# A change to a kernel

A Trainium2 kernel in raw Bass. Each change is traced through the code before it is run; then its result is given, and at the end why.

## The inputs

From the reference program:

~~~python
kernel_name = 'mk_xattn_ffn_d1_seqx_r8_ce7f29'
~~~

The reference program's inputs, by name, type and shape:

~~~text
x: float32 [8, 256, 128]
ctx_1024: float32 [8, 256, 128]
L0_xattn_Wq: float32 [128, 128]
L0_xattn_Wk: float32 [128, 128]
L0_xattn_Wv: float32 [128, 128]
L0_xattn_Wo: float32 [128, 128]
L0_xattn_bq: float32 [128]
L0_xattn_bk: float32 [128]
L0_xattn_bv: float32 [128]
L0_xattn_bo: float32 [128]
L0_ffn_shared_up: float32 [2, 64, 128]
L0_ffn_shared_down: float32 [2, 128, 64]
L0_ffn_routed_up: float32 [16, 64, 128]
L0_ffn_routed_down: float32 [16, 128, 64]
L0_ffn_router_w: float32 [16, 128]
~~~

## The kernel

This version passes the check below. Parts that the changes do not touch are left out, as marked.

~~~python
from contextlib import ExitStack
import numpy as np
import concourse.bass as bass
from concourse import mybir
F32 = mybir.dt.float32
F32R = mybir.dt.float32r
BF16 = mybir.dt.bfloat16
U32 = mybir.dt.uint32
ALU = mybir.AluOpType
ACT = mybir.ActivationFunctionType
AX = mybir.AxisListType.X
P = 128
BANK = 512
class Turn:
    def __init__(self, at, first, batches):
        self.at, self.first, self.batches = at, first, batches
    def batch(self, lag):
        c = self.at - lag
        return None if isinstance(c, int) and not 0 <= c < self.batches else c
    def side(self, lag):
        return (self.first - lag) % 2
def count(n):
    return max(n, 0) if isinstance(n, int) else n
def xattn_moe_kernel(nc, x, ctx_t, wq_t, wk_t, wv_t, wo_t, bq, bk, bv, bo, sup_t, rup_t, sdown, rdown, router_t,
                     ident, ident_bf, future, spread, expert_no, head_rows, out):
    NB, S, E = x.shape
    T = NB * S
    H, DH = 16, 8
    QB = S // P
    G, J = 4, 4
    UNITS = 12
    NR, TOPK = router_t.shape[1], 4
    NCH = (sup_t.shape[1] + rup_t.shape[1]) // P
    NTT = T // P
    NCT = T // BANK
    PAIRS = ((0, 3), (0, 4), (0, 5), (1, 3), (1, 4), (2, 3))
    MROWS, MROW0 = 2, 96
    VW = 32
    VSTEP = VW // DH
    LAST_LAG = 4
    X_PARTS = ((0, 2), (2, 4), (4, 8), (8, 12), (12, 16))
    QK_TICK = 1
    x_v = x.rearrange("b (t p) e -> p (b t) e", p=P)
    out_v = out.rearrange("b (t p) e -> p (b t) e", p=P)
    with ExitStack() as stack:
        def sb(name, shape, dt):
            return stack.enter_context(nc.sbuf_tensor("sb_" + name, shape, dt))
        def sem(name):
            return stack.enter_context(nc.semaphore("s_" + name))
        psum = stack.enter_context(nc.psum_tensor("psum", [P, 8, BANK], F32))
        BANK_M, MB, BANK_S, SB, BANK_PV, BANK_A, BANK_B = 0, 3, 3, 2, 5, 6, 7
        id_f = sb("id_f", [P, P], F32)
# ... lines 53 to 75 left out
        x2 = sb("x2", [P, NTT, E], F32)
# ... lines 77 to 121 left out
        UP_BANKS, NF = 3, 4
        DOWN_LAG = 3
        gel = [probs[2 * (n // 3)][:, BANK * (n % 3):BANK * (n % 3) + BANK] for n in range(NF + 1)]
        hid = [probs[2 * (n // 3) + 1][:, BANK * (n % 3):BANK * (n % 3) + BANK] for n in range(NF + 1)]
        buf = [k % NF for k in range(NCH - 1)] + [NF]
        hid_h = [sb(f"hid_h{n}", [P, BANK], F32R) for n in range(NF + 1)]
        hid_l = [sb(f"hid_l{n}", [P, BANK], F32R) for n in range(NF + 1)]
        y_t = o_raw[:, 0:2, :].rearrange("p g q -> p (g q)")
        y = o_raw[:, 2:4, :].rearrange("p g (a e) -> p (g a) e", e=E)
        x_in = [sem(f"x_in{q}") for q in range(len(X_PARTS))]
        id_in, w_in, c_in, ff_in = sem("id_in"), sem("w_in"), sem("c_in"), sem("ff_in")
        mask_in = sem("mask_in")
        zero_set, half_set, ones_set, ones_in, v_ones_set = (sem("zero_set"), sem("half_set"), sem("ones_set"),
# ... lines 135 to 139 left out
        pads_set = sem("pads_set")
        w_hi, w_lo, spr_set = sem("w_hi"), sem("w_lo"), sem("spr_set")
        ctx_in = [sem(f"ctx_in{s}") for s in range(2)]
        qk_ps, qk_hi, qk_less = sem("qk_ps"), sem("qk_hi"), sem("qk_less")
        qk_mid, qk_lo = sem("qk_mid"), sem("qk_lo")
        op_in = [sem(f"op_in{h}") for h in range(2)]
        v_ps, v_read = sem("v_ps"), sem("v_read")
        m_ps, m_max = sem("m_ps"), sem("m_max")
        m_split, mt_ps, mt_read = sem("m_split"), sem("mt_ps"), sem("mt_read")
        m_in = [sem(f"m_in{h}") for h in range(2)]
        s_ps, s_exp, s_mask = sem("s_ps"), sem("s_exp"), sem("s_mask")
        pv_ps, pv_read = sem("pv_ps"), sem("pv_read")
        num_in, den_in, rden_in = sem("num_in"), sem("den_in"), sem("rden_in")
        den_inv, rden_ps, att_done, o_ps, x2_done = sem("den_inv"), sem("rden_ps"), sem("att_done"), sem("o_ps"), sem("x2_done")
        stats2, rstd2, xn2_done = sem("stats2"), sem("rstd2"), sem("xn2_done")
        xn2t_ps, xn2t_read, xh_done, xl_done = sem("xn2t_ps"), sem("xn2t_read"), sem("xh_done"), sem("xl_done")
        r_ps, r_exp, r_step = sem("r_ps"), sem("r_exp"), sem("r_step")
        g_step, g_last = sem("g_step"), sem("g_last")
        gt_ps, gt_read = sem("gt_ps"), sem("gt_read")
        u_ps, gate_ps, u_gelu, hid_done = sem("u_ps"), sem("gate_ps"), sem("u_gelu"), sem("hid_done")
        hid_hi, hid_lo, d_ps, d_read, y_ps, y_done = (sem("hid_hi"), sem("hid_lo"), sem("d_ps"), sem("d_read"),
                                                      sem("y_ps"), sem("y_done"))
        out_done, unused = sem("out_done"), sem("unused")
        RSTEPS = 11
        block = stack.enter_context(nc.Block())
        def attention(turn_of):
            for i in range(NB + LAST_LAG):
                turn_of(Turn(i, i, NB))
        early_units = ((8, 9, 10), (0, 1, 2, 3, 4, 6, 8, 9, 10), tuple(range(UNITS)))
        early = {at: m for m, at in enumerate([(NB + 1 + i, t) for i, units in enumerate(early_units) for t in units])}
        def early_chunk(turn, t):
            m = early.get((turn.at, t)) if isinstance(turn.at, int) else None
            return None if m is None else divmod(m, NCH)
        def late(turn, t):
            return t + 2 if turn.at >= NB + 2 else t
        def last_scores(turn):
            return isinstance(turn.at, int) and turn.at == NB + 1
        def exp_units(turn, t):
            return [n for n in (2 * t, 2 * t + 1) if n < UNITS] if last_scores(turn) else [t]
        def sums(turn, t):
            c2, c3 = turn.batch(2), turn.batch(3)
            if last_scores(turn):
                steps = {1: [(c3, 3)], 3: [(c2, 0)], 4: [(c2, 1)], 6: [(c2, 2)], 7: [(c2, 3)]}
            elif isinstance(turn.at, int) and turn.at > NB + 1:
                steps = {}
            else:
                steps = {1: [(c3, 3)], 5: [(c2, 0)], 8: [(c2, 1)], 11: [(c2, 2)]}
            return [(c, g) for c, g in steps.get(t, []) if c is not None]
        def sums_read(turn, t):
            c2, c3 = turn.batch(2), turn.batch(3)
            if last_scores(turn):
                steps = {1: [(c3, 1)], 5: [(c2, 0)], 8: [(c2, 1)]}
            elif isinstance(turn.at, int) and turn.at > NB + 1:
                steps = {}
            else:
                steps = {1: [(c3, 1)], 9: [(c2, 0)]}
            return [(c, n) for c, n in steps.get(t, []) if c is not None]
        def pairs(queue, side, half, *which):
            heads = slice(half * H // 2, (half + 1) * H // 2)
            rows = slice(half * P // 2, (half + 1) * P // 2)
            for n in which:
                a, b = PAIRS[n]
                row = n // 2 + 64 * (n % 2)
                queue.dma_start(qk_op[side][row:row + 32:4, heads, :, :], qk2[side][rows, a:b + 1:b - a, :])\
                    .then_inc(op_in[half], 16)
        def weight_piece(turn, t, unit):
            at = UNITS * (turn.at - 3) + t - 3
            if not 0 <= at < 2 * UNITS or at % 3 != unit:
                return None
            w = NCH * P // 4
            return at // UNITS, slice(w * (at % UNITS // 3), w * (at % UNITS // 3) + w)
        def projection(turn, t, unit):
            if isinstance(turn.at, int) and turn.at < 2:
                return {(0, unit): Turn(0, 0, NB), (0, UNITS - 1): Turn(1, 1, NB)}.get((turn.at, t))
            return turn if t == unit and turn.batch(0) is not None else None
# ... lines 215 to 221 left out
        def bank_free(turn, bank, step):
            order = users[bank]
            at = [u[0] for u in order].index(step)
            for back in range(1, 3 * len(order)):
                name, lag, reader, per, which = order[(at - back) % len(order)]
                c = Turn(turn.at - (0 if back <= at else 1 + (back - at - 1) // len(order)), 0, NB).batch(lag)
                if c is not None:
                    return reader, count(per * c + which)
            return None
        @block.sync
        def _(sp):
            def load_x(q):
                tiles = slice(*X_PARTS[q])
                sp.dma_start(x2[:, tiles, :], x_v[:, tiles, :]).then_inc(x_in[q], 16)
            def load_ctx(c):
                sp.wait_ge(v_ps, count(c - 2))
                sp.dma_start(ctx3[c % 3][:, :], ctx_t[:, c * S:(c + 1) * S]).then_inc(ctx_in[c % 2], 16)
            load_x(0)
            sp.dma_start(id_f[:, :], ident).then_inc(id_in, 16)
            def operands(c, side, half):
                if c < 2:
                    sp.wait_ge(zeros_set[side], 2)
                if c == 1:
                    sp.wait_ge(m_ps, 1)
                sp.wait_ge(s_ps, count(UNITS * (c - 2) + UNITS // 2 * (half + 1)))
                sp.wait_ge(qk_hi, 2 * c + 2)
                pairs(sp, side, half, 0)
                sp.wait_ge(qk_mid, c + 1)
                pairs(sp, side, half, 1, 3, 4)
                sp.wait_ge(qk_lo, c + 1)
                pairs(sp, side, half, 2, 5)
            def maxima(c, side, half):
                heads = slice(half * H // 2, (half + 1) * H // 2)
                sp.wait_ge(mt_read, count(2 * c + 1 + half))
                sp.dma_start(q_op[side][MROW0:MROW0 + MROWS, heads, :], m_t[half][:, :]).then_inc(m_in[half], 16)
            def turn_of(turn):
# ... lines 258 to 288 left out
                if c is not None:
                    sp.wait_ge(den_inv, count(c + 1))
                    sp.wait_ge(rden_ps, count(c))
                    sp.dma_start(rden_h[0:H, :], rden[:, :]).then_inc(rden_in, 16)
                c = turn.batch(0)
                if c is not None:
                    operands(c, turn.side(0), 0)
                c = turn.batch(1)
                if c is not None:
                    maxima(c, turn.side(1), 0)
                if turn.at == 2:
                    for dst, src in ((up_f[:, 0:P], sup_t), (up_f[:, P:NCH * P], rup_t), (dn_f[:, 0:E], sdown),
                                     (dn_f[:, E:NCH * E].rearrange("p (c h) -> p c h", h=E), rdown), (spr_b[:, :, :], spread)):
                        sp.dma_start(dst, src).then_inc(ff_in, 16)
            attention(turn_of)
            with sp.Fori(0, NCT) as n:
                sp.wait_ge(y_done, n + 2)
                sp.dma_start(out_v[:, bass.ds(n * (BANK // P), BANK // P), :], y).then_inc(out_done, 16)
            sp.wait_ge(out_done, 16 * (NCT + 1))
        @block.gpsimd
        def _(pool):
            nc.gpsimd.memset(zero[:, :], 0.0).then_inc(zero_set, 1)
            nc.gpsimd.memset(halfs[:, :], -0.5).then_inc(half_set, 1)
            def rstd_1(q):
                tiles = slice(*X_PARTS[q])
                pool.wait_ge(stats1, 2 * tiles.stop)
                nc.gpsimd.tensor_scalar(var1[:, tiles], mv1[:, tiles, 1], 1e-5, None, ALU.add).then_inc(rstd1, 1)
                pool.wait_ge(rstd1, 2 * q + 1)
                nc.gpsimd.tensor_tensor(rs1[:, tiles], var1[:, tiles], halfs[:, tiles], ALU.pow).then_inc(rstd1, 1)
            def lo_part(dst, full, high, n=slice(None)):
                return nc.gpsimd.tensor_tensor(dst[:, n], full[:, n], high[:, n].bitcast(F32), ALU.subtract)
            def select(c, t):
                g, u = divmod(t, 3)
                pool.wait_ge(s_exp, count(UNITS * c + t + 1))
                if u < 2:
                    v = probs[g][:, u * BANK:(u + 1) * BANK].rearrange("p (j q) -> p j q", j=2)[:, :, 0:P]
                else:
                    v = probs[g][:, J * S:J * S + J * P].rearrange("p (j q) -> p j q", j=J)
                nc.gpsimd.affine_select(out=v, in_=v, compare_op=ALU.is_ge, fill=0.0, base=0,
                                        pattern=[[0, v.shape[1]], [1, P]], channel_multiplier=-1).then_inc(s_mask, 1)
            def add_bo(q):
                tiles = slice(4 * q, 4 * q + 4)
                pool.wait_ge(xn_done, 4 * q + 4)
                pool.wait_ge(bo_done, 1)
                nc.gpsimd.tensor_tensor(x2[:, tiles, :], x2[:, tiles, :],
                                        bo_sb[:, :].unsqueeze(1).to_broadcast([P, 4, E]), ALU.add).then_inc(resid, 1)
            def project(turn):
                c = turn.batch(0)
                qk = qk2[turn.side(0)]
                pool.wait_ge(qk_mid, count(c + 1))
                nc.gpsimd.tensor_tensor(qk[:, 2:6:3, :], qk_res[:, :, :], qk[:, 1:5:3, :], ALU.subtract).then_inc(qk_lo, 1)
            def split_gates(c):
                pool.wait_ge(r_step, RSTEPS * (c + 1))
                nc.gpsimd.tensor_copy(g_parts[:, :, 0, :], gate[:, :, :]).then_inc(g_step, 1)
                pool.wait_ge(g_step, c + 1)
                nc.gpsimd.tensor_tensor(g_parts[:, :, 1, :], gate[:, :, :], g_parts[:, :, 0, :].bitcast(F32), ALU.subtract)\
                    .then_inc(g_last, 1)
            def turn_of(turn):
                for t in range(UNITS):
                    c = turn.batch(4)
                    if t == 0 and c is not None:
                        pool.wait_ge(stats2, count(4 * c + 4))
                        nc.gpsimd.tensor_scalar(var2[:, :], mv2[:, :, 1], 1e-5, None, ALU.add).then_inc(rstd2, 1)
                        pool.wait_ge(rstd2, count(2 * c + 1))
                        nc.gpsimd.tensor_tensor(rs2[:, :], var2[:, :], halfs[:, 0:QB], ALU.pow).then_inc(rstd2, 1)
# ... lines 354 to 362 left out
                    if piece is not None:
                        which, cols = piece
                        pool.wait_ge(w_hi, 4 * which + cols.stop // (NCH * P // 4))
                        lo_part((up_l, dn_l)[which], (up_f, dn_f)[which], (up_h, dn_h)[which], cols).then_inc(w_lo, 1)
                    if (turn.at, t) in ((2, 2), (2, 5), (2, 8), (3, 8)):
                        add_bo(((2, 2), (2, 5), (2, 8), (3, 8)).index((turn.at, t)))
# ... lines 369 to 376 left out
                    if t == late(turn, 6) and c is not None:
                        pool.wait_ge(xh_done, count(c + 1))
                        nc.gpsimd.tensor_tensor(xl[:, bass.ds(c * S, S)], xn2_t[:, :],
                                                xh[:, bass.ds(c * S, S)].bitcast(F32), ALU.subtract).then_inc(xl_done, 1)
                if not isinstance(turn.at, int):
                    return
# ... lines 383 to 405 left out
        def _(act):
# ... lines 407 to 414 left out
            def gelu(n, k):
                at = n * NCH + k
                act.wait_ge(u_ps, at + 1)
                act.wait_ge(hid_done, count(at - NF + 1))
                nc.scalar.activation(gel[buf[k]], psum[:, k % UP_BANKS, :], ACT.Gelu).then_inc(u_gelu, 1)
            def high(n, k):
                at = n * NCH + k
                act.wait_ge(hid_done, at + 1)
                act.wait_ge(d_ps, count(at - NF + 1))
                nc.scalar.copy(hid_h[buf[k]][:, :], hid[buf[k]]).then_inc(hid_hi, 1)
            def read_d(n):
                act.wait_ge(d_ps, (n + 1) * NCH)
                act.wait_ge(y_ps, n + 1)
                nc.scalar.copy(y_t, psum[:, 5, :]).then_inc(d_read, 1)
            def chunk(n, k, first):
                gelu(n, k)
                if k > 0:
                    high(n, k - 1)
                elif not first:
                    high(n - 1, NCH - 1)
                if k == DOWN_LAG - 1 and not first:
                    read_d(n - 1)
            def read_gates(c):
                act.wait_ge(gt_ps, c + 1)
                nc.scalar.copy(gate_t[:, c * S:(c + 1) * S], psum[:, BANK_A, 0:S]).then_inc(gt_read, 1)
            def read_xn(q):
                act.wait_ge(xnt_ps, q + 1)
                a, b = X_PARTS[q]
                nc.scalar.copy(xn_t[:, P * a:P * b], psum[:, xn_bank[q], 0:P * (b - a)]).then_inc(xnt_read, 1)
            def read_pv(c, n):
                act.wait_ge(pv_ps, count(G * c + 2 * n + 2))
                act.wait_ge(num_in, count(16 * c))
                act.wait_ge(den_in, count(16 * c))
                nc.scalar.copy(o_raw[:, 2 * n:2 * n + 2, :].rearrange("p g q -> p (g q)"), psum[:, BANK_PV, :])\
                    .then_inc(pv_read, 1)
            def read_maxima(c, half):
                act.wait_ge(mt_ps, count(2 * c + 1 + half))
                act.wait_ge(m_in[half], count(16 * c))
                nc.scalar.copy(m_t[half][:, :], psum[0:MROWS * H // 2, BANK_B, 0:S // 2].bitcast(BF16)).then_inc(mt_read, 1)
            def project(turn):
                c = turn.batch(0)
                act.wait_ge(qk_ps, count(c + 1))
                for half in range(2):
                    act.wait_ge(op_in[half], count(96 * (c - 1)))
                if isinstance(c, int) and c == 0:
                    act.wait_ge(w_in, 64)
                for n, bias in enumerate((bq_sb, bk_sb)):
                    nc.scalar.activation(qk2[turn.side(0)][:, 3 * n, :], psum[:, BANK_A, S * n:S * n + S], ACT.Identity,
                                         bias=bias[:, :]).then_inc(qk_hi, 1)
            def turn_of(turn):
                for t in range(UNITS):
                    c = turn.batch(2)
                    for n in exp_units(turn, t) if c is not None else []:
                        g, u = divmod(n, 3)
                        act.wait_ge(s_ps, count(UNITS * c + n + 1))
                        nc.scalar.activation(probs[g][:, u * BANK:(u + 1) * BANK], psum[:, BANK_S + n % SB, :], ACT.Exp,
                                             scale=float(DH) ** -0.5).then_inc(s_exp, 1)
# ... lines 472 to 474 left out
                    if piece is not None:
                        which, cols = piece
                        act.wait_ge(ff_in, 16 * 5)
                        nc.scalar.copy((up_h, dn_h)[which][:, cols], (up_f, dn_f)[which][:, cols]).then_inc(w_hi, 1)
                    if turn.at == 5 and t in (2, 4, 7, 9):
                        if t == 2:
                            act.wait_ge(pads_set, 3)
                        cols = slice(2 * (2, 4, 7, 9).index(t), 2 * (2, 4, 7, 9).index(t) + 2)
                        nc.scalar.copy(spr[0:2 * NR, P * cols.start:P * cols.stop],
                                       spr_b[0:2 * NR, cols, :].rearrange("p c e -> p (c e)")).then_inc(spr_set, 1)
                    for c, n in sums_read(turn, t):
                        read_pv(c, n)
# ... lines 487 to 490 left out
                    if t == late(turn, 3) and c is not None:
                        act.wait_ge(xn2t_ps, count(c + 1))
                        nc.scalar.copy(xn2_t[:, :], psum[:, BANK_B, 0:S]).then_inc(xn2t_read, 1)
                        nc.scalar.copy(xh[:, bass.ds(c * S, S)], psum[:, BANK_B, 0:S]).then_inc(xh_done, 1)
                    c = turn.batch(1)
                    if t == 7 and c is not None:
                        read_maxima(c, 0)
                    c = turn.batch(4)
                    if t == late(turn, 7) and c is not None:
                        act.wait_ge(r_step, count(RSTEPS * c + 5))
                        nc.scalar.activation(ex[:, :, :], lgm[:, :, :], ACT.Exp).then_inc(r_exp, 1)
                    c = turn.batch(1)
                    if t == 10 and c is not None:
                        act.wait_ge(v_ps, count(c + 1))
                        act.wait_ge(pv_ps, count(G * (c - 1)))
                        if isinstance(c, int) and c < 2:
                            act.wait_ge(v_ones_set, 2)
                        nc.scalar.copy(v_op[turn.side(1)][:, :, :, 0:VW:VSTEP],
                                       psum[:, BANK_A, 0:QB * P].rearrange("p (a h d) -> p a h d", a=QB, h=H)).then_inc(v_read, 1)
                    c = turn.batch(4)
                    if t == 11 and c is not None and turn.at < NB + 2:
                        read_gates(c)
                    if (turn.at, t) == (NB + 3, 2):
                        read_gates(NB - 2)
                    if isinstance(turn.at, int) and (turn.at, t) in xn_units:
                        read_xn(xn_units[turn.at, t])
                    if (turn.at, t) == (0, 9):
                        act.wait_ge(zeros_set[0], 2)
                        act.wait_ge(qk_hi, 2)
                        pairs(act, 0, 1, 0)
                    at = early_chunk(turn, t)
                    if at == (1, 0):
                        act.wait_ge(num_in, 16 * NB)
                        act.wait_ge(den_in, 16 * NB)
                    if at is not None:
                        chunk(*at, at[0] == 0)
                if turn.at == 0:
                    act.wait_ge(qk_mid, 1)
                    pairs(act, 0, 1, 1, 3, 4)
                    act.wait_ge(qk_lo, 1)
                    pairs(act, 0, 1, 2, 5)
            read_xn(0)
            attention(turn_of)
            for m in range(len(early), NCT * NCH):
                chunk(*divmod(m, NCH), False)
                if divmod(m, NCH) == (NCT - 2, NCH - 2):
                    read_gates(NB - 1)
            high(NCT - 1, NCH - 1)
            read_d(NCT - 1)
        @block.vector
        def _(dve):
            def gated(n, k):
                at = n * NCH + k
                dve.wait_ge(u_gelu, at + 1)
                dve.wait_ge(hid_lo, count(at - NF + 1))
                if k == 0:
                    nc.vector.tensor_copy(hid[buf[k]], gel[buf[k]]).then_inc(hid_done, 1)
                else:
                    dve.wait_ge(gate_ps, (NCH - 1) * n + k)
                    nc.vector.tensor_tensor(hid[buf[k]], gel[buf[k]], psum[:, 3 + k % 2, :], ALU.mult)\
                        .then_inc(hid_done, 1)
            def low(n, k):
                at = n * NCH + k
                dve.wait_ge(hid_hi, at + 1)
                dve.wait_ge(d_ps, count(at - NF + 1))
                nc.vector.tensor_tensor(hid_l[buf[k]][:, :], hid[buf[k]], hid_h[buf[k]][:, :].bitcast(F32),
                                        ALU.subtract).then_inc(hid_lo, 1)
            def finish(n):
                dve.wait_ge(y_ps, n + 2)
                dve.wait_ge(out_done, 16 * (n + 1))
                nc.vector.tensor_tensor(y, psum[:, BANK_B, :].rearrange("p (a e) -> p a e", e=E),
                                        x2[:, bass.ds(n * (BANK // P), BANK // P), :], ALU.add).then_inc(y_done, 1)
            def chunk(n, k, first):
                gated(n, k)
                if k > 0:
                    low(n, k - 1)
                elif not first:
                    low(n - 1, NCH - 1)
                if (n, k) == (2, 0):
                    finish(0)
                if k == DOWN_LAG + 1 and n > 1:
                    finish(n - 1)
            def stats_1(q):
                tiles = range(*X_PARTS[q])
                dve.wait_ge(x_in[q], 16)
                for a in tiles:
                    nc.vector.bn_stats(st1[:, a, :], x2[:, a, :]).then_inc(stats1, 1)
                for n, a in enumerate(tiles):
                    dve.wait_ge(stats1, 2 * tiles[0] + n + 1)
                    nc.vector.bn_aggr(mv1[:, a, :], st1[:, a, :]).then_inc(stats1, 1)
                dve.wait_ge(stats1, 2 * tiles[-1] + 2)
            def apply_1(q):
                dve.wait_ge(rstd1, 2 * q + 2)
                for a in range(*X_PARTS[q]):
                    nc.vector.tensor_scalar(xn[:, a, :], x2[:, a, :], mv1[:, a, 0:1], rs1[:, a:a + 1],
                                            ALU.subtract, ALU.mult).then_inc(xn_done, 1)
            def split_maxima(c, side, half):
                heads = slice(half * H // 2, (half + 1) * H // 2)
                m = mx[side][:, :, heads]
                high, low = (m_parts[half][:, :, n, :] for n in range(2))
                if c == 0:
                    dve.wait_ge(pads_set, 2)
                dve.wait_ge(m_max, count(UNITS * c + UNITS // 2 * (half + 1)))
                dve.wait_ge(mt_ps, count(2 * c - 1 + half))
                nc.vector.tensor_scalar(high, m, -1.0, None, ALU.mult).then_inc(m_split, 1)
                dve.wait_ge(m_split, count(4 * c + 2 * half + 1))
                nc.vector.scalar_tensor_tensor(low, m, -1.0, high, ALU.mult, ALU.subtract).then_inc(m_split, 1)
            def choose(c, t):
                def after(n):
                    dve.wait_ge(r_step, count(RSTEPS * c + n))
# ... lines 601 to 615 left out
                if t == 8:
                    after(6)
                    nc.vector.tensor_reduce(chosen[:, :, :], is_top[:, :, :, :], AX, ALU.add).then_inc(r_step, 1)
                    dve.wait_ge(r_exp, count(c + 1))
                    nc.vector.tensor_reduce(exs[:, :], ex[:, :, :], AX, ALU.add).then_inc(r_step, 1)
                if t == 9:
                    after(8)
# ... lines 623 to 627 left out
            def project(turn):
                c = turn.batch(0)
                qk = qk2[turn.side(0)]
                dve.wait_ge(qk_lo, count(c))
                dve.wait_ge(qk_hi, count(2 * c + 2))
                for n, bias in enumerate((bq_sb, bk_sb)):
                    nc.vector.scalar_tensor_tensor(qk_res[:, n, :], psum[:, BANK_A, S * n:S * n + S], bias[:, :],
                                                   qk[:, 3 * n, :], ALU.add, ALU.subtract).then_inc(qk_less, 1)
                dve.wait_ge(qk_less, count(2 * c + 2))
                nc.vector.tensor_copy(qk[:, 1:5:3, :], qk_res[:, :, :]).then_inc(qk_mid, 1)
            def turn_of(turn):
                for t in range(UNITS):
                    c = turn.batch(1)
                    if c is not None:
                        g, u = divmod(t, 3)
                        dve.wait_ge(m_ps, count(UNITS * c + t + 1))
                        if u < 2:
                            src = psum[:, BANK_M + t % MB, :].rearrange("p (j k) -> p j k", j=2)
                            dst = mx[turn.side(1)][:, 1, J * g + 2 * u:J * g + 2 * u + 2]
                        else:
                            src = psum[:, BANK_M + t % MB, :].rearrange("p (j k) -> p j k", j=J)
                            dst = mx[turn.side(1)][:, 0, J * g:J * g + J]
                        nc.vector.tensor_reduce(dst, src, AX, ALU.max).then_inc(m_max, 1)
                        if t in (5, 11):
                            split_maxima(c, turn.side(1), t // 6)
# ... lines 653 to 675 left out
                    if t == 9 and c is not None:
                        dve.wait_ge(rden_ps, count(c + 1))
                        dve.wait_ge(num_in, count(16 * (c + 1)))
                        dve.wait_ge(o_ps, count(c))
                        nc.vector.tensor_tensor(att[:, :], psum[:, BANK_B, 0:S], num[:, :], ALU.mult).then_inc(att_done, 1)
                    c = turn.batch(3)
                    if t == 11 and c is not None:
                        dve.wait_ge(o_ps, count(c + 1))
                        dve.wait_ge(resid, c // 2 + 1)
                        rows = x2[:, bass.ds(c * QB, QB), :]
                        nc.vector.tensor_tensor(rows, psum[:, BANK_B, 0:QB * P].rearrange("p (a e) -> p a e", a=QB), rows,
                                                ALU.add).then_inc(x2_done, 1)
                        dve.wait_ge(x2_done, count(c + 1))
                        dve.wait_ge(rstd2, count(2 * c))
                        for a in range(QB):
                            nc.vector.bn_stats(st2[:, a, :], x2[:, bass.ds(c * QB + a, 1), :].rearrange("p a e -> p (a e)"))\
                                .then_inc(stats2, 1)
                        for a in range(QB):
# ... lines 694 to 701 left out
                        chunk(*at, at[0] == 0)
                if turn.at == 0:
                    stats_1(3)
                if turn.at == 1:
                    dve.wait_ge(bv_ps, 1)
                    nc.vector.tensor_tensor(bo_sb[:, :], bo_sb[:, :], psum[:, BANK_S, 0:E], ALU.add).then_inc(bo_done, 1)
            for side in range(2):
                nc.vector.memset(v_op[side][:, :, :, :], 1.0).then_inc(v_ones_set, 1)
            for q in range(2):
                stats_1(q)
                apply_1(q)
            attention(turn_of)
            for m in range(len(early), NCT * NCH):
                chunk(*divmod(m, NCH), False)
            low(NCT - 1, NCH - 1)
            finish(NCT - 1)
        @block.tensor
        def _(pe):
            mm = nc.tensor.matmul
            def wait_bank(turn, bank, step):
                got = bank_free(turn, bank, step)
                if got is not None:
                    pe.wait_ge(*got)
            def up(n, k):
                at = n * NCH + k
                cols = bass.ds(n * BANK, BANK)
                w = slice(P * k, P * k + P)
                pe.wait_ge(u_gelu, count(at - UP_BANKS + 1))
                mm(psum[:, k % UP_BANKS, :], up_h[:, w], xh[:, cols], start=True, stop=False)
                mm(psum[:, k % UP_BANKS, :], up_h[:, w], xl[:, cols], start=False, stop=False)
                mm(psum[:, k % UP_BANKS, :], up_l[:, w], xh[:, cols], start=False, stop=True).then_inc(u_ps, 1)
                if k > 0:
                    pe.wait_ge(hid_done, count(at - 1) if isinstance(at, int) else at - 1)
                    mm(psum[:, 3 + k % 2, :], spr[:, P * (k - 1):P * k], gate_t[:, cols], start=True, stop=True).then_inc(gate_ps, 1)
            def down(n, k):
                at = n * NCH + k
                w = slice(E * k, E * k + E)
                if k == 0:
                    pe.wait_ge(d_read, n)
                pe.wait_ge(hid_hi, at + 1)
                mm(psum[:, 5, :], dn_h[:, w], hid_h[buf[k]][:, :], start=(k == 0), stop=False)
                mm(psum[:, 5, :], dn_l[:, w], hid_h[buf[k]][:, :], start=False, stop=False)
                pe.wait_ge(hid_lo, at + 1)
                mm(psum[:, 5, :], dn_h[:, w], hid_l[buf[k]][:, :], start=False, stop=(k == NCH - 1)).then_inc(d_ps, 1)
            def transpose_y(n):
                pe.wait_ge(d_read, n + 1)
                pe.wait_ge(y_done, n + 1)
                for a in range(BANK // P):
                    last = nc.tensor.transpose(psum[:, BANK_B, P * a:P * a + P], y_t[:, P * a:P * a + P], id_f[:, :])
                last.then_inc(y_ps, 1)
            def chunk(n, k, first):
                up(n, k)
                if k >= DOWN_LAG:
                    down(n, k - DOWN_LAG)
                elif not first:
                    down(n - 1, NCH - DOWN_LAG + k)
                if n > 0 and k == (NCH - 1 if n == 1 else DOWN_LAG):
                    transpose_y(n - 1)
            def transpose_xn(q):
                a, b = X_PARTS[q]
                pe.wait_ge(xn_done, b)
                if q == 2:
                    pe.wait_ge(xnt_read, q - 1)
                if q > 2:
                    pe.wait_ge(mt_read, 2 * (q - 2))
                for n in range(b - a):
                    last = nc.tensor.transpose(psum[:, xn_bank[q], P * n:P * n + P], xn[:, a + n, :], id_f[:, :])
                last.then_inc(xnt_ps, 1)
            def max_unit(c, side, t):
                g, u = divmod(t, 3)
                if t % 6 == 0:
                    pe.wait_ge(op_in[t // 6], count(96 * (c + 1)))
                pe.wait_ge(m_max, count(UNITS * c + t - MB + 1))
                bank = psum[:, BANK_M + t % MB, :]
                if u < 2:
# ... lines 777 to 780 left out
                    for n, h in enumerate(heads):
                        last = mm(v[:, n, :], q_op[side][0:MROW0, h, P:2 * P], k_op[side][0:MROW0, h, :], start=False,
                                  stop=(n == 1), skip_group_check=True)
                else:
# ... lines 785 to 787 left out
                    for n in range(J):
                        last = mm(v[:, n, :], q_op[side][0:MROW0, J * g + n, 0:P], k_op[side][0:MROW0, J * g + n, 0:P],
                                  start=False, stop=(n == J - 1), skip_group_check=True)
                last.then_inc(m_ps, 1)
            def exp_unit(c, side, t):
                g, u = divmod(t, 3)
                if t % 6 == 0:
                    pe.wait_ge(m_in[t // 6], count(16 * (c + 1)))
                pe.wait_ge(s_exp, count(UNITS * c + t - SB + 1))
                if (c, t) == (0, 0):
                    pe.wait_ge(bo_done, 1)
                bank = psum[:, BANK_S + t % SB, :]
                if u < 2:
                    for n in range(2):
                        h = J * g + 2 * u + n
                        last = mm(bank[:, S * n:S * n + S], k_op[side][:, h, 0:P], q_op[side][:, h, :], start=True, stop=True)
                else:
                    for n in range(J):
                        h = J * g + n
                        last = mm(bank[:, P * n:P * n + P], k_op[side][:, h, P:2 * P], q_op[side][:, h, P:2 * P],
                                  start=True, stop=True)
                last.then_inc(s_ps, 1)
            def pv(c, side, g):
                pe.wait_ge(s_mask, count(UNITS * c + 3 * g + 3))
                if g == 0:
                    pe.wait_ge(v_read, count(c + 1))
                if g % 2 == 0:
                    pe.wait_ge(pv_read, count(2 * c + g // 2))
                col = S * (g % 2)
                bank = psum[:, BANK_PV, :]
                for j in range(J):
                    mm(bank[32 * j:32 * j + 32, col:col + S], v_op[side][:, 0, J * g + j, :],
                       probs[g][:, S * j:S * j + S], start=True, stop=False)
                for j in range(J):
                    last = mm(bank[32 * j:32 * j + 32, col + P:col + S], v_op[side][:, 1, J * g + j, :],
                              probs[g][:, J * S + P * j:J * S + P * j + P], start=False, stop=True)
                last.then_inc(pv_ps, 1)
            def transpose_maxima(turn, c, half):
                pe.wait_ge(m_split, count(4 * c + 2 * half + 2))
                if half == 0 and turn.at in (2, 3):
                    pe.wait_ge(xnt_read, turn.at + 2)
                wait_bank(turn, BANK_B, f"max{half}")
                bank = psum[:, BANK_B, :].bitcast(BF16)
                for a in range(QB):
                    last = nc.tensor.transpose(bank[:, P * a:P * a + P],
                                               m_parts[half][:, a, :, :].rearrange("p m h -> p (m h)"), id_b[:, :])
                last.then_inc(mt_ps, 1)
            def transpose_gates(turn, c):
                pe.wait_ge(g_last, c + 1)
                wait_bank(turn, BANK_A, "gates")
                for a in range(QB):
                    last = nc.tensor.transpose(psum[:, BANK_A, P * a:P * a + P],
                                               g_parts[:, a, :, :].rearrange("p n r -> p (n r)").bitcast(F32), id_f[:, :])
                last.then_inc(gt_ps, 1)
            def project(turn):
                c = turn.batch(0)
                pe.wait_ge(ctx_in[c % 2], 16 * (c // 2 + 1))
                wait_bank(turn, BANK_A, "qk")
                mm(psum[:, BANK_A, S:2 * S], wk_sb[:, :], ctx3[c % 3][:, :], start=True, stop=True)
                if isinstance(c, int):
                    pe.wait_ge(xnt_read, c + 1 if c < 2 else c // 2 + 2)
                mm(psum[:, BANK_A, 0:S], wq_sb[:, :], xn_t[:, bass.ds(c * S, S)], start=True, stop=True).then_inc(qk_ps, 1)
            def turn_of(turn):
                for t in range(UNITS):
                    c = turn.batch(1)
                    if c is not None:
                        max_unit(c, turn.side(1), t)
                    c = turn.batch(2)
                    if c is not None:
                        for n in exp_units(turn, t):
                            exp_unit(c, turn.side(2), n)
                        if t == 0:
                            transpose_maxima(turn, c, 1)
                    for c, g in sums(turn, t):
                        pv(c, turn.side(3 if g == 3 and not (last_scores(turn) and t > 1) else 2), g)
                    p = projection(turn, t, QK_TICK)
                    if p is not None:
                        project(p)
                    c = turn.batch(4)
                    if t == late(turn, 3) and c is not None:
                        pe.wait_ge(xn2_done, count(QB * (c + 1)))
                        wait_bank(turn, BANK_B, "xn2")
                        for a in range(QB):
                            last = nc.tensor.transpose(psum[:, BANK_B, P * a:P * a + P], xn2[:, a, :], id_f[:, :])
                        last.then_inc(xn2t_ps, 1)
                    if t == late(turn, 5) and c is not None:
                        pe.wait_ge(xn2t_read, count(c + 1))
                        wait_bank(turn, BANK_A, "router")
                        for a in range(QB):
                            last = mm(psum[:, BANK_A, NR * a:NR * a + NR], xn2_t[:, P * a:P * a + P], rw_sb[:, :],
                                      start=True, stop=True)
                        last.then_inc(r_ps, 1)
                    c = turn.batch(1)
                    if t == 7 and c is not None:
                        transpose_maxima(turn, c, 0)
                    if t == 9 and c is not None:
# ... lines 884 to 886 left out
                        for a in range(QB):
                            last = mm(psum[:, BANK_A, P * a:P * a + P], ctx3[c % 3][:, P * a:P * a + P], wv_sb[:, :],
                                      start=True, stop=True)
                        last.then_inc(v_ps, 1)
                    c = turn.batch(3)
                    if t == 9 and c is not None:
                        pe.wait_ge(rden_in, count(16 * (c + 1)))
                        wait_bank(turn, BANK_B, "rden")
                        mm(psum[:, BANK_B, 0:S], hrow[:, :], rden_h[:, :], start=True, stop=True).then_inc(rden_ps, 1)
                    if t == 11 and c is not None:
                        pe.wait_ge(att_done, count(c + 1))
                        wait_bank(turn, BANK_B, "o")
                        for a in range(QB):
                            last = mm(psum[:, BANK_B, P * a:P * a + P], att[:, P * a:P * a + P], wo_sb[:, :],
                                      start=True, stop=True)
                        last.then_inc(o_ps, 1)
                    c = turn.batch(4)
                    if t == 11 and c is not None and turn.at < NB + 2:
                        transpose_gates(turn, c)
                    if (turn.at, t) == (NB + 3, 2):
                        transpose_gates(Turn(NB + 2, NB + 2, NB), NB - 2)
                    if isinstance(turn.at, int) and (turn.at, t) in xn_units:
                        transpose_xn(xn_units[turn.at, t])
                    at = early_chunk(turn, t)
                    if at == (0, 0):
                        pe.wait_ge(w_lo, 8)
                        pe.wait_ge(spr_set, 4)
                        pe.wait_ge(ff_in, 16 * 5)
                        pe.wait_ge(xl_done, BANK // S)
                        pe.wait_ge(gt_read, BANK // S + 1)
                        pe.wait_ge(m_max, UNITS * NB)
                        pe.wait_ge(s_exp, UNITS * NB)
                    if at == (0, 1):
                        pe.wait_ge(pv_read, 2 * NB)
                    if at == (1, NCH - 1):
                        pe.wait_ge(xh_done, NB)
                    if at == (2, 0):
                        pe.wait_ge(xl_done, 3 * BANK // S)
                        pe.wait_ge(gt_read, 3 * BANK // S + 1)
                    if at == (1, 0):
                        pe.wait_ge(xl_done, 2 * BANK // S)
                        pe.wait_ge(gt_read, 2 * BANK // S + 1)
                    if at is not None:
                        chunk(*at, at[0] == 0)
                if not isinstance(turn.at, int):
                    return
                if turn.at == 0:
                    pe.wait_ge(mask_in, 32)
                if turn.at == 1:
# ... lines 936 to 938 left out
                    pe.wait_ge(xnt_read, 3)
            pe.sem_inc(y_ps, 1)
            pe.sem_inc(y_done, 1)
            pe.sem_inc(out_done, 16)
            pe.wait_ge(id_in, 16)
            transpose_xn(0)
            pe.wait_ge(w_in, 64)
            attention(turn_of)
            for m in range(len(early), NCT * NCH):
                if divmod(m, NCH) == (NCT - 1, 0):
                    pe.wait_ge(xl_done, NB)
                    pe.wait_ge(gt_read, NB + 1)
                chunk(*divmod(m, NCH), False)
                if divmod(m, NCH) == (NCT - 2, NCH - 2):
                    transpose_gates(Turn(NB + 3, NB + 3, NB), NB - 1)
            for k in range(NCH - DOWN_LAG, NCH):
                down(NCT - 1, k)
            transpose_y(NCT - 1)
def kernel(x, ctx_1024, L0_xattn_Wq, L0_xattn_Wk, L0_xattn_Wv, L0_xattn_Wo, L0_xattn_bq, L0_xattn_bk, L0_xattn_bv,
           L0_xattn_bo, L0_ffn_shared_up, L0_ffn_shared_down, L0_ffn_routed_up, L0_ffn_routed_down, L0_ffn_router_w):
    import concourse.bacc as bacc
    import ml_dtypes
    from concourse.bass_utils import run_bass_kernel_spmd
    nb, s, e = x.shape
    heads, dh = 16, 8
    n = np.arange(e).reshape(2, heads // 2, dh).transpose(0, 2, 1).reshape(-1)
    r = np.arange(e).reshape(4, 4, dh).transpose(1, 2, 0).reshape(-1)
    n_routed, ed, _ = L0_ffn_routed_up.shape
    n_shared = L0_ffn_shared_up.shape[0]
    pairs = n_routed // 2
    spread = np.zeros((3, n_routed, pairs, 128), np.float32)
    for c in range(pairs):
        for half in range(2):
            spread[:, 2 * c + half, c, ed * half:ed * half + ed] = 1.0
    head_rows = np.zeros((heads, 4, dh, 4), np.float32)
    for h in range(heads):
        head_rows[h, h // 4, :, h % 4] = 1.0
    future = np.where(np.arange(128)[None, :] > np.arange(128)[:, None], -1e30, 0.0)
    arrays = {
        "x": x,
        "ctx_t": np.asarray(ctx_1024).reshape(nb * s, e).T,
        "wq_t": np.asarray(L0_xattn_Wq)[n].T,
        "wk_t": np.asarray(L0_xattn_Wk)[n].T,
        "wv_t": np.asarray(L0_xattn_Wv).T,
        "wo_t": np.asarray(L0_xattn_Wo)[:, r].T,
        "bq": np.asarray(L0_xattn_bq)[n][:, None],
        "bk": np.asarray(L0_xattn_bk)[n][:, None],
        "bv": np.asarray(L0_xattn_bv)[r][:, None],
        "bo": L0_xattn_bo,
        "sup_t": np.asarray(L0_ffn_shared_up).reshape(n_shared * ed, e).T,
        "rup_t": np.asarray(L0_ffn_routed_up).reshape(n_routed * ed, e).T,
        "sdown": np.asarray(L0_ffn_shared_down).transpose(0, 2, 1).reshape(n_shared * ed, e),
        "rdown": np.asarray(L0_ffn_routed_down).transpose(0, 2, 1).reshape(pairs, 128, e).transpose(1, 0, 2),
        "router_t": np.asarray(L0_ffn_router_w).T,
        "ident": np.eye(128, dtype=np.float32),
        "ident_bf": np.eye(128).astype(ml_dtypes.bfloat16),
        "future": future.astype(ml_dtypes.bfloat16),
        "spread": spread.reshape(3 * n_routed, pairs, 128).astype(ml_dtypes.bfloat16),
        "expert_no": np.arange(n_routed, dtype=np.float32),
        "head_rows": head_rows.reshape(heads, e),
    }
    nc = bacc.Bacc("TRN2", target_bir_lowering=False, num_devices=1)
    given, args = {}, []
    for name, a in arrays.items():
        a = np.ascontiguousarray(a)
        given[f"in_{name}"] = a
        args.append(nc.dram_tensor(f"in_{name}", a.shape, mybir.dt.from_np(a.dtype), kind="ExternalInput").ap())
    args.append(nc.dram_tensor("out_0", (nb, s, e), mybir.dt.float32, kind="ExternalOutput").ap())
    xattn_moe_kernel(nc, *args)
    got = run_bass_kernel_spmd(nc, [given], core_ids=[0])
    return got.results[0]["out_0"]
~~~

## The check

Each version is built for the chip and then run in the instruction-level simulator with its race detector on. The run must end, and the outputs must be finite and agree with the reference within bounds. A version can fail by a data race, a semaphore race, a deadlock, NaN or inf, wrong values, a read of memory that it has not written, or a refusal by the build. The simulator fills memory that was never written with NaN and refuses most reads of bytes that still belong to an earlier tile. The race detector takes semaphore waits and drains, with what follows from them, as order. Queue order serves between TensorE's matmuls and transposes, except in the row-tile case below; on another engine it does not order a compute instruction's write after an earlier compute instruction's read, whatever the distance. It also counts as data races, when nothing orders them, two engines on one PSUM bank and 32-partition quadrant, reads included; two matmuls from different row tiles of one tiling mode into one bank and quadrant; and two Pool instructions in which different Q7 cores both read or both write the same 16 partitions, the cores being counted from each operand's start partition. A wait on an engine's compute instruction covers its earlier compute instructions. Most reads of SBUF or PSUM bytes last written under another tensor's name are refused, padding included.

## Change 1, to the kernel above

~~~diff
--- before.py
+++ after.py
@@ -160,6 +160,7 @@
         hid_hi, hid_lo, d_ps, d_read, y_ps, y_done = (sem("hid_hi"), sem("hid_lo"), sem("d_ps"), sem("d_read"),
                                                       sem("y_ps"), sem("y_done"))
         out_done, unused = sem("out_done"), sem("unused")
+        d_half, y_half, y_sum = ([sem(f"{name}{h}") for h in range(2)] for name in ("d_half", "y_half", "y_sum"))
         RSTEPS = 11
         block = stack.enter_context(nc.Block())
         def attention(turn_of):
@@ -301,10 +302,12 @@
                                      (dn_f[:, E:NCH * E].rearrange("p (c h) -> p c h", h=E), rdown), (spr_b[:, :, :], spread)):
                         sp.dma_start(dst, src).then_inc(ff_in, 16)
             attention(turn_of)
-            with sp.Fori(0, NCT) as n:
+            for n in range(NCT - 1):
                 sp.wait_ge(y_done, n + 2)
-                sp.dma_start(out_v[:, bass.ds(n * (BANK // P), BANK // P), :], y).then_inc(out_done, 16)
-            sp.wait_ge(out_done, 16 * (NCT + 1))
+                sp.dma_start(out_v[:, n * (BANK // P):(n + 1) * (BANK // P), :], y).then_inc(out_done, 16)
+            sp.wait_ge(y_sum[0], 1)
+            sp.dma_start(out_v[:, NTT - 4:NTT - 2, :], y[:, 0:2, :]).then_inc(out_done, 16)
+            sp.wait_ge(out_done, 16 * (NCT + 2))
         @block.gpsimd
         def _(pool):
             nc.gpsimd.memset(zero[:, :], 0.0).then_inc(zero_set, 1)
@@ -510,7 +513,7 @@
                     c = turn.batch(4)
                     if t == 11 and c is not None and turn.at < NB + 2:
                         read_gates(c)
-                    if (turn.at, t) == (NB + 3, 2):
+                    if (turn.at, t) == (NB + 3, 6):
                         read_gates(NB - 2)
                     if isinstance(turn.at, int) and (turn.at, t) in xn_units:
                         read_xn(xn_units[turn.at, t])
@@ -536,7 +539,12 @@
                 if divmod(m, NCH) == (NCT - 2, NCH - 2):
                     read_gates(NB - 1)
             high(NCT - 1, NCH - 1)
-            read_d(NCT - 1)
+            act.wait_ge(d_ps, NCT * NCH)
+            act.wait_ge(y_ps, NCT)
+            for h in range(2):
+                nc.scalar.copy(y_t[:, S * h:S * h + S], psum[:, 5, S * h:S * h + S]).then_inc(d_half[h], 1)
+            act.wait_ge(y_sum[1], 1)
+            act.dma_start(out_v[:, NTT - 2:NTT, :], y[:, 2:4, :]).then_inc(out_done, 16)
         @block.vector
         def _(dve):
             def gated(n, k):
@@ -714,7 +722,12 @@
             for m in range(len(early), NCT * NCH):
                 chunk(*divmod(m, NCH), False)
             low(NCT - 1, NCH - 1)
-            finish(NCT - 1)
+            dve.wait_ge(out_done, 16 * NCT)
+            for h in range(2):
+                dve.wait_ge(y_half[h], 1)
+                nc.vector.tensor_tensor(y[:, 2 * h:2 * h + 2, :],
+                                        psum[:, BANK_B - h, 0:S].rearrange("p (a e) -> p a e", e=E),
+                                        x2[:, NTT - 4 + 2 * h:NTT - 2 + 2 * h, :], ALU.add).then_inc(y_sum[h], 1)
         @block.tensor
         def _(pe):
             mm = nc.tensor.matmul
@@ -726,10 +739,17 @@
                 at = n * NCH + k
                 cols = bass.ds(n * BANK, BANK)
                 w = slice(P * k, P * k + P)
+                if at == 0:
+                    pe.wait_ge(w_lo, 8)
+                    pe.wait_ge(xl_done, BANK // S)
+                    pe.wait_ge(m_max, UNITS * NB)
                 pe.wait_ge(u_gelu, count(at - UP_BANKS + 1))
                 mm(psum[:, k % UP_BANKS, :], up_h[:, w], xh[:, cols], start=True, stop=False)
                 mm(psum[:, k % UP_BANKS, :], up_h[:, w], xl[:, cols], start=False, stop=False)
                 mm(psum[:, k % UP_BANKS, :], up_l[:, w], xh[:, cols], start=False, stop=True).then_inc(u_ps, 1)
+            def spread_gates(n, k):
+                at = n * NCH + k
+                cols = bass.ds(n * BANK, BANK)
                 if k > 0:
                     pe.wait_ge(hid_done, count(at - 1) if isinstance(at, int) else at - 1)
                     mm(psum[:, 3 + k % 2, :], spr[:, P * (k - 1):P * k], gate_t[:, cols], start=True, stop=True).then_inc(gate_ps, 1)
@@ -750,7 +770,9 @@
                     last = nc.tensor.transpose(psum[:, BANK_B, P * a:P * a + P], y_t[:, P * a:P * a + P], id_f[:, :])
                 last.then_inc(y_ps, 1)
             def chunk(n, k, first):
-                up(n, k)
+                if n > 0 or k > 1:
+                    up(n, k)
+                spread_gates(n, k)
                 if k >= DOWN_LAG:
                     down(n, k - DOWN_LAG)
                 elif not first:
@@ -858,6 +880,8 @@
                             exp_unit(c, turn.side(2), n)
                         if t == 0:
                             transpose_maxima(turn, c, 1)
+                    if (turn.at, t) in ((NB + 1, 2), (NB + 1, 5)):
+                        up(0, t // 3)
                     for c, g in sums(turn, t):
                         pv(c, turn.side(3 if g == 3 and not (last_scores(turn) and t > 1) else 2), g)
                     p = projection(turn, t, QK_TICK)
@@ -903,18 +927,14 @@
                     c = turn.batch(4)
                     if t == 11 and c is not None and turn.at < NB + 2:
                         transpose_gates(turn, c)
-                    if (turn.at, t) == (NB + 3, 2):
+                    if (turn.at, t) == (NB + 3, 6):
                         transpose_gates(Turn(NB + 2, NB + 2, NB), NB - 2)
                     if isinstance(turn.at, int) and (turn.at, t) in xn_units:
                         transpose_xn(xn_units[turn.at, t])
                     at = early_chunk(turn, t)
                     if at == (0, 0):
-                        pe.wait_ge(w_lo, 8)
                         pe.wait_ge(spr_set, 4)
-                        pe.wait_ge(ff_in, 16 * 5)
-                        pe.wait_ge(xl_done, BANK // S)
                         pe.wait_ge(gt_read, BANK // S + 1)
-                        pe.wait_ge(m_max, UNITS * NB)
                         pe.wait_ge(s_exp, UNITS * NB)
                     if at == (0, 1):
                         pe.wait_ge(pv_read, 2 * NB)
@@ -953,7 +973,12 @@
                     transpose_gates(Turn(NB + 3, NB + 3, NB), NB - 1)
             for k in range(NCH - DOWN_LAG, NCH):
                 down(NCT - 1, k)
-            transpose_y(NCT - 1)
+            pe.wait_ge(y_done, NCT)
+            for h in range(2):
+                pe.wait_ge(d_half[h], 1)
+                for a in (2 * h, 2 * h + 1):
+                    last = nc.tensor.transpose(psum[:, BANK_B - h, P * (a % 2):P * (a % 2) + P], y_t[:, P * a:P * a + P], id_f[:, :])
+                last.then_inc(y_half[h], 1)
 def kernel(x, ctx_1024, L0_xattn_Wq, L0_xattn_Wk, L0_xattn_Wv, L0_xattn_Wo, L0_xattn_bq, L0_xattn_bk, L0_xattn_bv,
            L0_xattn_bo, L0_ffn_shared_up, L0_ffn_shared_down, L0_ffn_routed_up, L0_ffn_routed_down, L0_ffn_router_w):
     import concourse.bacc as bacc
~~~

### Trace

1. The diff, hunk by hunk.
- New semaphores `d_half[0..1]`, `y_half[0..1]`, `y_sum[0..1]`.
- SP: the `Fori` store loop becomes a Python loop over NCT-1 chunks; a half store `y[:, 0:2, :]` after `y_sum[0]`; final wait `16 * (NCT + 2)`.
- ACT: `read_gates(NB - 2)` moves from (NB+3, 2) to (NB+3, 6); bank 6, `gate_t`, `gt_ps`, `gt_read`.
- ACT tail: `read_d(NCT - 1)` becomes two half copies from bank 5 into `y_t`, then a store of `y[:, 2:4, :]` from the ACT queue.
- DVE tail: `finish(NCT - 1)` becomes two half adds from banks 7 and 6.
- PE `up`: waits `w_lo`, `xl_done`, `m_max` at `at == 0`; the gate matmul is split off as `spread_gates`.
- PE `chunk`: `up` skipped for (0,0) and (0,1).
- PE `turn_of`: `up(0, 0)` at (NB+1, 2), `up(0, 1)` at (NB+1, 5); banks 0 and 1.
- PE: `transpose_gates(NB - 2)` moves to tick 6; four waits leave the (0,0) block.
- PE tail: transposes in halves into banks 7 and 6.

2. Sizes. `X_PARTS` ends at 16, so NTT = 16, T = 2048, NCT = 4. `y_t` spans two `o_raw` rows and one bank, so S = 256, NB = 8, QB = 2, E = 128. Spread columns run to 8 pairs, so NCH = 9. `early`: turn 9 ticks 8, 9, 10 give m = 0..2; turn 10 gives m = 3..11; turn 11 ticks 0..11 give m = 12..23. So (2,0) is m = 18, at (11, 6). The tail loop runs m = 24..35.

3. Early `up(0,0)` at (9, 2), bank 0; `up(0,1)` at (9, 5), bank 1. Banks 0..2 are the max banks, read by DVE `tensor_reduce`. `pe.wait_ge(m_max, UNITS * NB)` = 96 covers every read, and the later `up(0,1)` sits behind it in the PE stream. `u_gelu` waits count to 0. ACT `gelu` waits `u_ps` 1 and 2, incremented in the same order as before. Exp units of turn 9 use banks 3, 4 only.

4. Can those waits hang at tick 2? `m_max` 96: DVE batch(1) = 7 is turn 8, all earlier. `w_lo` 8: `weight_piece` needs `12*(turn-3)+t-3 < 24`, finished by turn 5. `xl_done` 2: batches 0, 1 at lag 4, turns 4 and 5. All satisfied by work of earlier turns. The removed `ff_in` wait: `up_h` comes from ACT after `act.wait_ge(ff_in, 16 * 5)`, then `w_hi`, Pool, `w_lo`, so it is implied. `xh` is covered since Pool waits `xh_done` before `xl_done`. `spr` remains behind `spr_set` 4, and `s_exp` 96 still precedes the gate matmul into bank 4 at (9, 9).

5. Gates at (11, 6). In PE order `transpose_gates` precedes the early-chunk block of the same tick, which waits `gt_read` ≥ 3*2+1 = 7. ACT runs `read_gates(6)` at (11, 6) before its chunk (2,0), after `gt_ps` 7. Increments before: batches 0..5 at tick 11 of turns 4..9 give 6; the final wait `NB + 1` = 9 shows one more increment in lines left out. So 7 means batches 0..5, which chunk n = 2 (batches 4, 5) needs. Consistent, no cycle.

6. Bank 6 at the moved transpose. `wait_bank(Turn(10,...), BANK_A, "gates")` gives the same wait as before, from `users` (left out). The router matmul for batch 7 is at `late(turn, 5)` = tick 7 of turn 11, still after tick 6. Its wait resolves to the previous turn's "gates" user, Turn 10 lag 4 = batch 6, the read at ACT (11, 6), which needs only `gt_ps`. PE issues it at tick 6. `g_parts` reuse by Pool for batch 7 is in lines left out; batch 7's router follows the transpose through that bank wait, and `split_gates` waits `r_step`, so the rewrite lies after it.

7. Tail counts. `y_ps`, `y_done` start at 1, `out_done` at 16. `transpose_y` runs for 0, 1, 2: `y_ps` ends at 4. `finish` 0, 1, 2: `y_done` ends at 4. SP stores n = 0..2 wait 2, 3, 4; `out_done` reaches 64. Two half stores bring it to 96 = 16*(4+2). SP's final wait covers the ACT-issued store.

8. Is any wait on `out_done` ambiguous? DVE waits 16, 32, 48 in `finish`; each next store needs the `y_done` of that finish, so one store is in flight. DVE tail waits 64, and both half stores depend on `y_sum`, which follows that wait. The two half stores are in flight together, but the only wait on them is the full 96; no wait at 80 exists. The Trainium skill page "DMA: Bandwidth & Descriptors" warns about intermediate counts on a shared semaphore; only the total is used here.

9. ACT tail. `d_ps` 36 covers the last `down` into bank 5. `y_ps` ≥ 4 covers `transpose_y(2)`, the last reader of `y_t`. The copy of half 1 writes `y_t[:, 256:512]` while PE may read `y_t[:, 0:256]`: disjoint SBUF bytes. Bank 5 has ACT as sole user now. PE waits `d_half[h]` before reading each half.

10. PE writes to bank 7 (h = 0): last reader is `finish(2)`, closed by `pe.wait_ge(y_done, NCT)` = 4. DVE reads after `y_half[0]`. PE's h = 1 transposes go to bank 6, so no bank is shared with DVE's h = 0 read.

11. PE writes to bank 6 (h = 1), a new use. Last users: PE `transpose_gates(7)` at chunk (2,7), ACT `read_gates(7)`. `pe.wait_ge(gt_read, NB + 1)` at (3,0) covers that read; `d_half[1]` comes from ACT later still. The DVE router read of batch 7 precedes `g_last` 8, awaited in `transpose_gates`. DVE's new read of bank 6 follows `y_half[1]`, hence also ACT's read. Transposes write columns 0:128 and 128:256; DVE reads 0:256, all freshly written.

12. Values. a = 0, 1 map to tiles 12, 13, a = 2, 3 to tiles 14, 15; `x2[:, NTT-4+2h : NTT-2+2h]` = 12:14, 14:16; stores go to `out_v` 12:14 and 14:16. Shapes [128, 2, 128] match. `y` overwrite is behind `out_done` 64. DVE's h = 1 write touches `y[:, 2:4]`, disjoint from SP's read of `y[:, 0:2]`. One PSUM input per DVE op; ACT may issue a plain DMA. `x2` was written by DVE earlier behind `x2_done` waits.

13. Semaphore count. About 85 plus 6; the Trainium skill gives 256 per core. Small growth.

14. Weighing. No fault found in the printed lines. The riskiest new access is the PE transpose into bank 6 in the tail, closed by `pe.wait_ge(gt_read, NB + 1)`; next is the early `up(0,0)` into bank 0, closed by `m_max` 96. Residual risk lies in unprinted `users` and Pool lines around the moved gates step. The version is forecast to pass.

Verdict before the run: it passes the check (chance of passing: 80 in 100).

### Result

The version passed the check. It also gave the right result on a Trainium2 chip.

## Why change 1 passed

A near version failed with a data race:

~~~text
PsumBankConflict: PSUM bank conflict (core 0): DVE READ(psum) and the earlier Activation READ(psum) both use PSUM bank 5, partitions 0-31, and nothing orders them: the earlier instruction is Activation instruction #289 and engine DVE is only synchronized with Activation instructions through #288.
Prior Instruction I-1412 : ACT TensorCopy wait:S[s_y_ps]>=4 out=[dt.float32@sb_o_raw_set:[[1024, 128], [1, 256]]] in=[dt.float32@psum_set+2560:[[4096, 128], [1, 256]]]  update:S[s_d_half0]++1
Current Instruction I-2395 : DVE TensorCopy wait:S[s_y_ps]>=4 out=[dt.float32@sb_o_raw_set+256:[[1024, 128], [1, 256]]] in=[dt.float32@psum_set+2816:[[4096, 128], [1, 256]]]  update:S[s_d_half1]++1
~~~

From that version to this one:

~~~diff
--- before.py
+++ after.py
@@ -542,5 +542,6 @@
             act.wait_ge(d_ps, NCT * NCH)
             act.wait_ge(y_ps, NCT)
-            nc.scalar.copy(y_t[:, 0:S], psum[:, 5, 0:S]).then_inc(d_half[0], 1)
+            for h in range(2):
+                nc.scalar.copy(y_t[:, S * h:S * h + S], psum[:, 5, S * h:S * h + S]).then_inc(d_half[h], 1)
             act.wait_ge(y_sum[1], 1)
             act.dma_start(out_v[:, NTT - 2:NTT, :], y[:, 2:4, :]).then_inc(out_done, 16)
@@ -722,12 +723,9 @@
                 chunk(*divmod(m, NCH), False)
             low(NCT - 1, NCH - 1)
-            dve.wait_ge(d_ps, NCT * NCH)
-            dve.wait_ge(y_ps, NCT)
-            nc.vector.tensor_copy(y_t[:, S:2 * S], psum[:, 5, S:2 * S]).then_inc(d_half[1], 1)
             dve.wait_ge(out_done, 16 * NCT)
             for h in range(2):
                 dve.wait_ge(y_half[h], 1)
                 nc.vector.tensor_tensor(y[:, 2 * h:2 * h + 2, :],
-                                        psum[:, BANK_B, S * h:S * h + S].rearrange("p (a e) -> p a e", e=E),
+                                        psum[:, BANK_B - h, 0:S].rearrange("p (a e) -> p a e", e=E),
                                         x2[:, NTT - 4 + 2 * h:NTT - 2 + 2 * h, :], ALU.add).then_inc(y_sum[h], 1)
         @block.tensor
@@ -980,5 +978,5 @@
                 pe.wait_ge(d_half[h], 1)
                 for a in (2 * h, 2 * h + 1):
-                    last = nc.tensor.transpose(psum[:, BANK_B, P * a:P * a + P], y_t[:, P * a:P * a + P], id_f[:, :])
+                    last = nc.tensor.transpose(psum[:, BANK_B - h, P * (a % 2):P * (a % 2) + P], y_t[:, P * a:P * a + P], id_f[:, :])
                 last.then_inc(y_half[h], 1)
 def kernel(x, ctx_1024, L0_xattn_Wq, L0_xattn_Wk, L0_xattn_Wv, L0_xattn_Wo, L0_xattn_bq, L0_xattn_bk, L0_xattn_bv,
~~~

The tail splits the last chunk in two halves, and the risk is two engines on one PSUM bank. The Trainium skill, page "PSUM — Partial Sum Buffer", states the rule: two engines on one bank and quadrant collide, reads against reads and disjoint columns included. The message applies the same rule.

In the near version ACT copied `psum[:, 5, 0:S]` (I-1412, `psum_set+2560`) and DVE copied `psum[:, 5, S:2 * S]` (I-2395, `psum_set+2816`). The columns are disjoint, but both lie in bank 5. Both engines waited on `d_ps` and `y_ps`, which PE increments; neither waited on the other. DVE was ordered with ACT only through #288, and the copy was #289.

This version puts both copies in the loop `for h in range(2): nc.scalar.copy(y_t[:, S * h:S * h + S], psum[:, 5, ...])`, so ACT alone reads bank 5, after `d_ps` 36.

The near version also sent both halves' transposes to `BANK_B`. PE's second-half write waited only on `y_done` and `d_half[1]`, so nothing printed orders it against DVE's first-half read; that is a likely second conflict (not run alone). `BANK_B - h` puts the halves in banks 7 and 6. `pe.wait_ge(y_done, NCT)` frees bank 7, and `pe.wait_ge(gt_read, NB + 1)` frees bank 6.

The trace in hindsight. Step 9 decided it: "Bank 5 has ACT as sole user now". Step 10 closed the second hazard by placing the halves in banks 7 and 6. The message confirms `y_ps` at 4 and the 256-column halves.

Step 14 ranked bank 6 as the riskiest access; the near run failed on bank 5.

Four steps rested on left-out lines: step 5 (the extra `gt_read` increment inferred from `NB + 1`), step 6 (the order in `users`), step 11 (the router read in `choose`) and step 13 (the estimate of 85 semaphores). The pass settles the doubt about the gates step moved to tick 6: no race or deadlock was reported.

To carry over. When a PSUM evacuation or transpose is split into halves to overlap engines, list which engines touch each bank and quadrant. Disjoint columns do not separate them, so each bank and quadrant needs one engine at a time, with an order between the two such as a semaphore, or a separate bank per half.
